# A change to a kernel

A Trainium2 kernel in raw Bass. Each change is traced through the code before it is run; then its result is given, and at the end why.

## The inputs

The reference program's inputs, by name, type and shape:

~~~text
L0_attn_x: float32 [8, 1024, 128]
L0_attn_A_log: float32 [128, 16]
L0_attn_D_param: float32 [128]
L0_attn_Wd: float32 [128, 128]
L0_attn_bd: float32 [128]
L0_attn_WB: float32 [128, 16]
L0_attn_bB: float32 [16]
L0_attn_WC: float32 [128, 16]
L0_attn_bC: float32 [16]
L0_attn_Wr: float32 [128, 4]
L0_attn_br: float32 [4]
L0_attn_up_w: float32 [4, 128, 512]
L0_attn_up_b: float32 [4, 512]
L0_attn_down_w: float32 [4, 512, 128]
L0_attn_down_b: float32 [4, 128]
L0_attn_ln_w: float32 [128]
L0_attn_ln_b: float32 [128]
L0_ffn_w_gate: int32 [384, 128]
L0_ffn_w_up: int32 [384, 128]
L0_ffn_w_down: int32 [128, 384]
~~~

## The kernel

This version passes the check below. Parts that the changes do not touch are left out, as marked.

~~~python
from contextlib import ExitStack
import numpy as np
import concourse.bass as bass
from concourse import mybir
F32 = mybir.dt.float32
F32R = mybir.dt.float32r
BF16 = mybir.dt.bfloat16
I32 = mybir.dt.int32
U32 = mybir.dt.uint32
ALU = mybir.AluOpType
ACT = mybir.ActivationFunctionType
X = mybir.AxisListType.X
NB, L, D = 8, 1024, 128
S = 16
E, F = 4, 512
NF = F // 128
H = 384
NH = H // 128
HALF = 512
NJ = HALF // 128
EPS = 1e-5
INV127 = 1.0 / 127.0
CLIP_B, CLIP_H = 2.0, 100.0
SAFE_B, SAFE_H = 1.98, 90.0
NDECAY, NSTATE, NPROD, NC, NW = 6, 3, 3, 3, 3
ROWS = 128
MAX_BLOCKS = L // ROWS + E - 1
W_DOWN, W_UPB = F, 2 * F
W_COLS = 2 * F + NF
WARM = 26
FIRST, LATE = 8, 9
SETUP = 21
class Chunk:
    def __init__(self, n, b, t0, w, before):
        self.n, self.b, self.t0, self.w = n, b, t0, w
        self.follows = t0 > 0
        self.tiles = w // ROWS
        self.halves = max(1, w // HALF)
        self.hw = min(w, HALF)
# ... lines 40 to 44 left out
        self.halves0 = p.halves0 + p.halves if p else 0
        self.twos0 = p.twos0 + S * (p.halves == 2) if p else 0
        self.blocks0 = p.blocks0 + p.blocks if p else 0
        self.groups0 = p.groups0 + len(p.groups) if p else 0
        self.with_half = [(p.with_half[c] + (p.halves > c)) if p else 0 for c in range(2)]
        self.with_group = [(p.with_group[g] + (len(p.groups) > g)) if p else 0 for g in range(3)]
CHUNKS = []
# ... lines 52 to 54 left out
NCH = len(CHUNKS)
PE_ORDER = [
# ... lines 57 to 76 left out
ACT_ORDER = [
# ... lines 78 to 80 left out
    (0, "decay", 5), (1, "softplus"), (0, "decay", 6), (0, "decay", 7), (-2, "norm", 0, 1), (-2, "x_high", 0),
    (0, "decay", 8), (-2, "x_low", 0), (0, "decay", 9), (-2, "gate", 0, 0), (-2, "gate", 0, 1), (-2, "gate", 0, 2),
    (-1, "router_exp"), (0, "decay", 10), (0, "decay", 11), (-1, "sort_copy", 0), (0, "decay", 12), (-1, "silu", 0),
    (1, "bc_mid"), (-1, "silu", 1), (-1, "result", 0), (-1, "silu", 2), (-1, "sort_copy", 1), (-1, "result", 1),
    (-1, "sort_copy", 2), (1, "widen"), (1, "x_scaled"), (-1, "silu", 3), (-1, "result", 2), (0, "decay", 13),
    (0, "decay", 14), (-2, "norm", 1, 1), (0, "decay", 15), (-1, "result", 3), (-1, "silu", 4), (-2, "norm", 0, 2),
    (-1, "silu", 5), (-1, "result", 4), (-2, "x_high", 1), (-1, "silu", 6), (-2, "x_low", 1), (-1, "result", 5),
    (-2, "gate", 1, 0), (-2, "gate", 1, 1), (-1, "result", 6),
]
DVE_ORDER = [
    (0, "scan", 8), (-2, "ff_mul", 0, 0), (-2, "ff_mul", 0, 1), (1, "b_max"), (0, "scan", 9), (-2, "ff_mul", 0, 2),
    (0, "scan", 10), (1, "bc_low"), (-2, "affine", 1), (-2, "stats", 1, 1), (0, "scan", 11), (1, "bound", 0),
    (-2, "stats", 0, 2), (0, "scan", 12), (0, "scan", 13), (1, "dx"), (1, "bound", 1), (1, "over"),
    (-2, "ff_mul", 1, 0), (-2, "ff_mul", 1, 1), (-1, "router_pick"), (-2, "ff_mul", 1, 2), (0, "scan", 14),
    (1, "flag"), (-2, "stats", 1, 2), (0, "scan", 15), (1, "scan", 0), (1, "scan", 1), (1, "scan", 2),
    (0, "router_shift"), (1, "scan", 3), (0, "slots"), (-1, "combine", 0), (1, "scan", 4), (-1, "stats", 0, 0),
    (1, "scan", 5), (-1, "centre", 0), (1, "scan", 6), (-1, "affine", 0), (-1, "stats", 0, 1), (1, "scan", 7),
    (-1, "combine", 1), (-1, "stats", 1, 0), (-1, "centre", 1), (2, "delta"),
]
POOL_ORDER = [
    (-1, "prod", 12), (-1, "prod", 13), (-1, "prod", 14), (-3, "rstd", 1, 2), (-1, "prod", 15), (0, "prod", 0),
# ... lines 102 to 109 left out
SP_ORDER = [
# ... lines 111 to 117 left out
PE_FIRST = [
]
ACT_FIRST = [
]
DVE_FIRST = [
]
POOL_FIRST = [
]
SP_FIRST = [
]
PE_LAST = [
# ... lines 129 to 134 left out
ACT_LAST = [
# ... lines 136 to 139 left out
    (-1, "gate", 1, 2), (-1, "norm", 0, 2), (-1, "norm", 1, 2),
]
DVE_LAST = [
    (-1, "affine", 1), (-1, "stats", 1, 1), (-1, "ff_mul", 0, 0), (-1, "ff_mul", 0, 1), (-1, "ff_mul", 0, 2),
    (-1, "ff_mul", 1, 0), (-1, "ff_mul", 1, 1), (-1, "ff_mul", 1, 2), (-1, "stats", 0, 2), (-1, "stats", 1, 2),
]
POOL_LAST = [
    (-1, "x_shift", 1), (-2, "rstd", 1, 2), (-1, "gather", 0), (-1, "gather", 1), (-1, "gather", 2),
# ... lines 148 to 150 left out
SP_LAST = [
# ... lines 152 to 160 left out
def ff_bank(c, h):
    return "T" if c.n == NCH - 1 and h == 1 else "D"
# ... lines 163 to 177 left out
def exists(c, task):
# ... lines 179 to 182 left out
        return task[1] < len(c.groups)
    if name in ("scatter", "gather"):
        return task[1] < c.tiles
    if name in ("x_turn", "x_rest", "x_high", "x_low", "ff_up", "gate", "ff_mul", "ff_down", "ff_part", "norm", "stats", "rstd",
                "centre", "affine", "x_shift", "combine", "b_spread", "bound"):
        return task[1] < c.halves
    if name == "spread":
        return task[2] < c.halves
    if name == "warm":
        return c.n == NCH - 1
    return True
def iterations():
    ahead = [t[0] for order in (PE_ORDER, ACT_ORDER, DVE_ORDER, POOL_ORDER, SP_ORDER) for t in order]
    return range(-max(ahead), NCH - min(ahead))
def tasks(first, order, last):
    own = {tuple(t) for t in first} | {(NCH + k, *task) for k, *task in last}
    for n, *task in first:
        yield (CHUNKS[n], *task)
    for i in iterations():
        for ahead, *task in order:
            if 0 <= i + ahead < NCH and exists(CHUNKS[i + ahead], task) and (i + ahead, *task) not in own:
                yield (CHUNKS[i + ahead], *task)
    for k, *task in last:
        yield (CHUNKS[NCH + k], *task)
def count_fills():
    number, so_far = {}, {}
    for c, *task in tasks(PE_FIRST, PE_ORDER, PE_LAST):
        if task[0] not in ("spread", "skip", "add", "ff_part", "warm"):
            for b in banks_of(c, task):
                so_far[b] = so_far.get(b, 0) + 1
                number[b, c.n, tuple(task)] = so_far[b]
    return number
FILLS = count_fills()
def fills(bank, c, task):
    return FILLS[bank, c.n, tuple(task)]
def ssm_moe_ffn_kernel(nc, xT, x, a_log, d_param, wd, bd, wbc, bbc, wr, br, w_pack, biases, aux,
                       ln_w, ln_b, wg, wu, wdn, ident_c, sel_c, rev_c, out):
    ctx = ExitStack()
    with ctx:
        def sb(name, shape, dt=F32):
            return ctx.enter_context(nc.sbuf_tensor(name, shape, dt))
        def pb(name, shape, dt=F32):
            return ctx.enter_context(nc.psum_tensor(name, shape, dt))
        def sem(name):
            return ctx.enter_context(nc.semaphore(name))
# ... lines 228 to 244 left out
        minus_ident = sb("minus_ident", [128, 128], F32R)
        ident127 = sb("ident127", [128, 128])
        selcol = sb("selcol", [128, S])
        sel = sb("sel", [128, S, 128], BF16)
        aux_sb = sb("aux_sb", [128, 129 + L // ROWS + MAX_BLOCKS])
        bias3 = sb("bias3", [96, D], BF16)
        of_block = sb("of_block", [96, 2, MAX_BLOCKS], BF16)
# ... lines 252 to 259 left out
        zb = sb("zb", [D, L])
        sp = sb("sp", [D, L])
        bcf = sb("bcf", [128, L])
        parts = sb("parts", [128, 2, L], BF16)
        bmax = sb("bmax", [128, 2 * NJ], BF16)
        delta = sb("delta", [D, 2, L])
        dx = sb("dx", [D, 2, L])
        dinv = sp
        x_abs = zb
        bnd = sb("bnd", [D, L])
        rest = bnd
        diag = sb("diag", [D, D])
        peak = sb("peak", [D, 4])
        over = sb("over", [D, 4])
# ... lines 274 to 276 left out
        carry = sb("carry", [D, S])
        decay = sb("decay", [D, NDECAY, L])
        state = sb("state", [D, NSTATE, L])
# ... lines 280 to 299 left out
        result = sb("result", [128, MAX_BLOCKS, D])
# ... lines 301 to 311 left out
        rstd = sb("rstd", [128, 2, NJ])
        minus_mean = sb("minus_mean", [128, 2, NJ])
        shift = sb("shift", [128, 2, NJ])
        c_rows = nc.dram_tensor("c_rows", (2, S, L), F32, kind="Internal").ap()
        rows_in = nc.dram_tensor("rows_in", (MAX_BLOCKS * ROWS, D), F32, kind="Internal").ap()
        rows_out = nc.dram_tensor("rows_out", (MAX_BLOCKS * ROWS, D), F32, kind="Internal").ap()
        psB = pb("psB", [D, L])
# ... lines 319 to 331 left out
        xt_in = sem("xt_in")
        out_done = [sem(f"out_done{h}") for h in range(2)]
        parts_high = sem("parts_high")
        rest_ready = sem("rest_ready")
        parts_mid = sem("parts_mid")
        parts_ready = sem("parts_ready")
        c_stored = sem("c_stored")
        softplus_steps = sem("softplus_steps")
# ... lines 340 to 342 left out
        dinv_ready = sem("dinv_ready")
        bnd_ready = sem("bnd_ready")
        flag_steps = sem("flag_steps")
# ... lines 346 to 349 left out
        inp_ready = sem("inp_ready")
        state_ready = sem("state_ready")
        first_scanned = sem("first_scanned")
# ... lines 353 to 355 left out
        slow_steps = sem("slow_steps")
        split_steps = sem("split_steps")
        carried = sem("carried")
        stats_local = sem("stats_local")
        y_copied = sem("y_copied")
        yT_copied = sem("yT_copied")
        router_steps = sem("router_steps")
# ... lines 363 to 373 left out
        stored = sem("stored")
        gathered = [sem(f"gathered{h}") for h in range(2)]
        mixed = [sem(f"mixed{h}") for h in range(2)]
        stats_steps = [sem(f"stats_steps{h}") for h in range(2)]
        rstd_steps = sem("rstd_steps")
        rstd_ready = [sem(f"rstd_ready{h}") for h in range(2)]
        normed = [sem(f"normed{h}") for h in range(2)]
# ... lines 381 to 385 left out
        def wait(eng, s, value):
            if value > 0:
                eng.wait_ge(s, value)
        def tokens(t, c, h):
            return t[:, h * HALF:h * HALF + c.hw]
# ... lines 391 to 393 left out
            def load_c(c, s):
                g = S * c.n + s
                if s == 0:
                    sp_.wait_ge(c_stored, 16 * (c.n + 1))
                wait(sp_, prod_ready, g - NC + 1)
                sp_.dma_start(c_wide[:, g % NC, 0:c.w], c_rows[c.n % 2, s:s + 1, 0:c.w].to_broadcast([D, c.w])
                              ).then_inc(c_in[g % NC], 16)
            def run(c, name, *args):
                n = c.n
                if name == "c":
                    load_c(c, *args)
                if name == "x":
                    for h in range(2):
                        wait(sp_, affined[h], c.with_half[h])
                    sp_.dma_start(xt[:, 0:c.tiles, :], x[c.b, c.t0:c.t0 + c.w, :].rearrange("(j p) d -> p j d", p=ROWS)
                                  ).then_inc(xt_in, 16)
                if name == "xT" and n > 0:
                    wait(sp_, state_ready, S * (c.n - 1))
                    wait(sp_, x_abs_ready, c.n - 1)
                    wait(sp_, skip_summed, c.n - 1)
                    wait(sp_, dx_ready, c.n - 1)
                    sp_.dma_start(xT_sb[:, c.n % 2, 0:c.w], xT[c.b][:, c.t0:c.t0 + c.w]).then_inc(xT_in[c.n % 2], 16)
                if name == "over":
                    sp_.wait_ge(flag_steps, 2 * n + 1)
                    sp_.dma_start(over_row[:, :], over[:, :]).then_inc(over_in, 16)
                if name == "weights":
                    (k,) = args
                    q = c.blocks0 + k
                    if k == 0:
                        sp_.wait_ge(blocks_ready, 2 * c.n + 1)
                    wait(sp_, result_ready, q - NW + 1)
                    e = sp_.value_load(block_expert[0:1, c.n % 2, k:k + 1], min_val=0, max_val=E - 1)
                    sp_.dma_start(weights[:, q % NW, :], w_pack[bass.ds(e, 1), :, :].rearrange("o p w -> p (o w)")
                                  ).then_inc(weights_in[q % NW], 16)
                if name == "rows":
                    sp_.wait_ge(scattered, 16 * (c.tiles0 + c.tiles))
                    wait(sp_, turned, c.groups0)
                    for g, (k0, k1) in enumerate(c.groups):
                        sp_.dma_start(y_sorted[:, k0:k1, :], rows_in.rearrange("(k p) d -> p k d", p=ROWS)[:, k0:k1, :]
                                      ).then_inc(sorted_in[g], 16)
                if name == "store":
                    (g,) = args
                    k0, k1 = c.groups[g]
                    sp_.wait_ge(result_ready, c.blocks0 + k1)
                    if g == 0:
                        wait(sp_, stored, 16 * c.groups0)
                        for h in range(2):
                            wait(sp_, gathered[h], 16 * NJ * c.with_half[h])
                    sp_.dma_start(rows_out.rearrange("(k p) d -> p k d", p=ROWS)[:, k0:k1, :], result[:, k0:k1, :]
                                  ).then_inc(stored, 16)
# ... lines 444 to 476 left out
        def _(pe):
            def spread_b(c, s, h):
                g = S * c.n + s
                p = c if s > 0 else CHUNKS[c.n - 1]
                if h == 0 and g > 0 and p.halves == 2:
                    pe.wait_ge(first_scanned, c.twos0 + s if s > 0 else p.twos0 + S)
                else:
                    wait(pe, state_ready, g)
                if s == 0:
                    pe.wait_ge(parts_ready, c.n + 1)
                    if c.n == 0:
                        pe.wait_ge(setup_dve, SETUP)
                pe.matmul(tokens(psB, c, h), sel[:, s, :], parts[:, c.n % 2, h * HALF:h * HALF + c.hw],
                          start=True, stop=True).then_inc(b_ready, 1)
            def add_turned(c, term, src, first, last, done):
                for j in range(c.tiles):
                    mm = pe.matmul(psY[:, j, :], src[:, j * ROWS:(j + 1) * ROWS], ident[:, :], is_transpose=True,
                                   start=(first and j % NJ == 0), stop=last, skip_group_check=True)
                mm.then_inc(done, 1)
            def add_skip(c):
                wait(pe, y_copied, c.n)
                pe.wait_ge(xT_in[c.n % 2], 16 * (c.n // 2 + 1))
                for j in range(c.tiles):
                    mm = pe.matmul(psY[:, j, :], xT_sb[:, c.n % 2, j * ROWS:(j + 1) * ROWS], diag[:, :],
                                   start=(j % NJ == 0), stop=False, skip_group_check=True)
                mm.then_inc(skip_summed, 1)
            def add_state(c, s):
                g = S * c.n + s
                pe.wait_ge(prod_ready, g + 1)
                add_turned(c, s, prod[:, g % NPROD, :], False, s == S - 1, summed)
            def add_ff(c, h, m):
                u, d = f"U{(m + NH) % 2}", ff_bank(c, h)
                pe.wait_ge(drained[u], fills(u, c, ("ff_up", h, m + NH)))
                for j in range(c.hj):
                    cols = slice(j * 128, (j + 1) * 128)
                    mm = pe.matmul(bank[d][:, cols], hh[:, m, cols], wdn_sb[:, m, :], start=False,
                                   stop=(m == NH - 1), skip_group_check=True)
                if m == NH - 1:
                    mm.then_inc(filled[d], 1)
            def keep_clock(c):
                pe.wait_ge(state_ready, S * (c.n + 1))
                pe.wait_ge(gathered[0], 16 * NJ * (c.with_half[0] + 1))
                for k in range(WARM):
                    pe.matmul(psB[:, 0:HALF], sel[:, 0, :], parts[:, c.n % 2, 0:HALF], start=True, stop=True)
            def fill(b, c, task):
                wait(pe, drained[b], fills(b, c, task) - 1)
            def run(c, name, *args):
# ... lines 524 to 663 left out
                run(*t)
        @block.scalar
        def _(act):
            act.wait_ge(first_in, 16 * FIRST)
            nc.scalar.activation(a_sb[:, :], a_sb[:, :], ACT.Exp).then_inc(setup_act, 1)
            act.wait_ge(setup_act, 1)
            nc.scalar.activation(a_sb[:, :], a_sb[:, :], ACT.Copy, scale=-1.0).then_inc(consts_ready, 1)
            act.wait_ge(consts_ready, 1)
            def run(c, name, *args):
                n = c.n
                w = slice(0, c.w)
                if name == "z_copy":
                    wait(act, flag_steps, 2 * n - 1)
                    for h, u in enumerate(("U0", "U1")[:c.halves]):
                        act.wait_ge(filled[u], fills(u, c, ("z",)))
                        nc.scalar.activation(tokens(zb, c, h), bank[u][:, 0:c.hw], ACT.Identity, bias=bd_sb[:, 0:1]
                                             ).then_inc(drained[u], 1)
                if name == "bc_copy":
# ... lines 682 to 685 left out
                    for h, u in enumerate(("U0", "U1")[:c.halves]):
                        act.wait_ge(filled[u], fills(u, c, ("bc",)))
                        nc.scalar.activation(tokens(bcf, c, h), bank[u][:, 0:c.hw], ACT.Identity, bias=bbc_sb[:, 0:1]
                                             ).then_inc(drained[u], 1)
                    wait(act, b_ready, S * CHUNKS[n - 1].halves0 if n > 0 else 0)
                    wait(act, prod_ready, S * (n - 1))
                    for u in ("U0", "U1")[:c.halves]:
                        act.wait_ge(drained[u], fills(u, c, ("bc",)))
                    nc.scalar.activation(parts[:, n % 2, w], bcf[:, w], ACT.Copy).then_inc(parts_high, 1)
                    act.dma_start(c_rows[n % 2, :, w], bcf[S:2 * S, w]).then_inc(c_stored, 16)
                if name == "bc_mid":
                    act.wait_ge(rest_ready, n + 1)
                    nc.scalar.activation(parts[64:128, n % 2, w], rest[64:128, w], ACT.Copy).then_inc(parts_mid, 1)
                if name == "softplus":
                    wait(act, flag_steps, 2 * n - 1)
                    for u in ("U0", "U1")[:c.halves]:
                        act.wait_ge(drained[u], fills(u, c, ("z",)))
                    nc.scalar.activation(sp[:, w], zb[:, w], ACT.Abs).then_inc(softplus_steps, 1)
# ... lines 704 to 714 left out
                                         ).then_inc(dinv_ready, 1)
                if name == "decay":
                    (s,) = args
                    g = S * n + s
                    act.wait_ge(delta_ready, n + 1)
                    wait(act, state_ready, g - NDECAY + 1)
                    nc.scalar.activation(decay[:, g % NDECAY, w], delta[:, n % 2, w], ACT.Exp, scale=a_sb[:, s:s + 1]
                                         ).then_inc(decay_ready, 1)
# ... lines 723 to 732 left out
                if name == "yT_copy":
                    if n > 0:
                        act.wait_ge(filled["T"], fills("T", CHUNKS[n - 1], ("logits",)))
                    for h, t in enumerate(banks_of(c, ("yT_turn",))):
                        act.wait_ge(filled[t], fills(t, c, ("yT_turn",)))
                        nc.scalar.activation(tokens(yT, c, h), bank[t][:, 0:c.hw], ACT.Copy).then_inc(drained[t], 1)
                        act.wait_ge(drained[t], fills(t, c, ("yT_turn",)))
                        act.sem_inc(yT_copied, 1)
                if name == "router_exp":
                    act.wait_ge(router_steps, 7 * n + 3)
                    nc.scalar.activation(ex[:, 0:c.tiles, :], rs[:, 0:c.tiles, :], ACT.Exp).then_inc(router_exp, 1)
                if name == "sort_copy":
                    (g,) = args
# ... lines 746 to 753 left out
                if name == "silu":
                    (k,) = args
                    q = c.blocks0 + k
                    u = f"U{k % 2}"
                    act.wait_ge(filled[u], fills(u, c, ("up", k)))
                    for f in range(NF):
                        ins = nc.scalar.activation(hid[:, k % 2, f, :], bank[u][:, f * ROWS:(f + 1) * ROWS], ACT.Silu,
                                                   bias=weights[:, q % NW, W_UPB + f:W_UPB + f + 1])
                    ins.then_inc(drained[u], 1)
                if name == "result":
                    (k,) = args
                    (d,) = banks_of(c, ("down", k))
                    act.wait_ge(filled[d], fills(d, c, ("down", k)))
                    wait(act, stored, 16 * c.groups0)
                    nc.scalar.activation(result[:, k, :], bank[d][:, 0:D], ACT.Copy).then_inc(drained[d], 1)
                    act.wait_ge(drained[d], fills(d, c, ("down", k)))
                    act.sem_inc(result_ready, 1)
# ... lines 771 to 802 left out
                if name == "x_low":
                    (h,) = args
                    d = ff_bank(c, h)
                    act.wait_ge(filled[d], fills(d, c, ("x_rest", h)))
                    nc.scalar.activation(x1l[:, 0:c.hw], bank[d][:, 0:c.hw], ACT.Copy).then_inc(drained[d], 1)
                    act.wait_ge(drained[d], fills(d, c, ("x_rest", h)))
                    act.sem_inc(x_low_ready[h], 1)
                if name == "gate":
                    h, m = args
                    u = f"U{m % 2}"
                    if m == 0 and (h > 0 or n > 0):
                        p = (c, h - 1) if h > 0 else (CHUNKS[n - 1], CHUNKS[n - 1].halves - 1)
                        d = ff_bank(*p)
                        act.wait_ge(filled[d], fills(d, p[0], ("ff_down", p[1])))
                    act.wait_ge(filled[u], fills(u, c, ("ff_up", h, m)))
                    nc.scalar.activation(hh[:, m, 0:c.hw], bank[u][:, 0:c.hw], ACT.Silu, scale=INV127
                                         ).then_inc(drained[u], 1)
# ... lines 820 to 823 left out
        def _(dve):
            v = nc.vector
            steps = [0]
            def setup(ins):
                steps[0] += 1
                ins.then_inc(setup_dve, 1)
                dve.wait_ge(setup_dve, steps[0])
# ... lines 831 to 847 left out
            v.memset(peak[:, :], 0.0).then_inc(consts_ready, 1)
            dve.wait_ge(consts_ready, 2)
            v.memset(first_block[:, 0:1], 0.0).then_inc(consts_ready, 1)
            setup(v.tensor_copy(sel[:, :, :], selcol[:, :].rearrange("p (s o) -> p s o", o=1).to_broadcast([128, S, 128])))
            setup(v.tensor_scalar(minus_ident[:, :], ident[:, :], -1.0, None, ALU.mult))
            setup(v.tensor_scalar(ident127[:, :], ident[:, :], 127.0, None, ALU.mult))
            dve.wait_ge(ff_in, 48)
# ... lines 855 to 859 left out
            def wide(t, n, d, partitions=128):
                return t.rearrange("p (n o) -> p n o", o=1).to_broadcast([partitions, n, d])
            def again(t, n, d, partitions=128):
                return t.rearrange("p (o e) -> p o e", o=1).to_broadcast([partitions, n, d])
# ... lines 864 to 881 left out
            def slow_input(c):
                p = psB[:, 0:c.w]
                v.tensor_tensor(p, delta[:, c.n % 2, 0:c.w], p, ALU.mult).then_inc(slow_steps, 1)
                dve.wait_ge(slow_steps, 1)
                v.tensor_scalar(p, p, CLIP_B, -CLIP_B, ALU.min, ALU.max).then_inc(slow_steps, 1)
                dve.wait_ge(slow_steps, 2)
                dve.sem_clear(slow_steps)
                v.tensor_tensor(p, p, xT_sb[:, c.n % 2, 0:c.w], ALU.mult).then_inc(inp_ready, c.halves)
# ... lines 890 to 893 left out
                def step(now, before):
                    if before is None:
                        v.tensor_copy(st[:, now], psB[:, now]).then_inc(slow_steps, 1)
                    else:
                        v.scalar_tensor_tensor(out=st[:, now], in0=a[:, now], scalar=before,
                                               in1=psB[:, now], op0=ALU.mult, op1=ALU.add).then_inc(slow_steps, 1)
                    dve.wait_ge(slow_steps, 1)
                    v.tensor_scalar(st[:, now], st[:, now], CLIP_H, -CLIP_H, ALU.min, ALU.max
                                    ).then_inc(slow_steps, 1)
                    dve.wait_ge(slow_steps, 2)
                    dve.sem_clear(slow_steps)
# ... lines 905 to 910 left out
            def run(c, name, *args):
# ... lines 912 to 918 left out
                if name == "delta":
                    dve.wait_ge(softplus_steps, 3 * (n + 1))
                    wait(dve, decay_ready, S * (n - 1))
                    v.scalar_tensor_tensor(out=delta[:, n % 2, w], in0=zb[:, w], scalar=0.0, in1=sp[:, w],
                                           op0=ALU.max, op1=ALU.add).then_inc(delta_ready, 1)
                if name == "dx":
                    dve.wait_ge(xT_in[n % 2], 16 * (n // 2 + 1))
                    dve.wait_ge(delta_ready, n + 1)
                    v.tensor_tensor(dx[:, n % 2, w], delta[:, n % 2, w], xT_sb[:, n % 2, w], ALU.mult
                                    ).then_inc(dx_ready, 1)
                if name == "bc_low":
                    dve.wait_ge(parts_mid, n + 1)
                    v.tensor_tensor(parts[96:128, n % 2, w], rest[96:128, w], parts[96:128, n % 2, w], ALU.subtract
                                    ).then_inc(parts_ready, 1)
                if name == "bound":
                    (h,) = args
                    dve.wait_ge(delta_ready, n + 1)
                    dve.wait_ge(parts_ready, n + 1)
                    dve.wait_ge(filled["T"], fills("T", c, ("b_spread", h)))
                    dve.wait_ge(bnd_ready, n + 1)
# ... lines 939 to 1033 left out
                if name == "stats":
# ... lines 1035 to 1041 left out
                    else:
                        dve.wait_ge(filled[d], fills(d, c, ("ff_down", h)))
                    wait(dve, rstd_ready[h], 3 * turn + k)
                    for j in range(c.hj):
                        jj = h * NJ + j
                        src = (moe[:, jj, :], attn[:, jj, :], bank[d][:, j * 128:(j + 1) * 128])[k]
                        ins = v.bn_stats(bst[:, h, j, :], src)
                    ins.then_inc(stats_local, 1)
                    dve.wait_ge(stats_local, 1)
                    dve.sem_clear(stats_local)
                    for j in range(c.hj):
                        ins = v.bn_aggr(mv[:, h, j, :], bst[:, h, j, :])
                    ins.then_inc(stats_steps[h], 1)
                if name == "centre":
                    (h,) = args
# ... lines 1057 to 1087 left out
                if name == "scan":
# ... lines 1089 to 1095 left out
                    with dve.If(clips[0] > 0):
                        dve.wait_ge(b_ready, spreads + c.halves)
                        slow_input(c)
                        dve.wait_ge(decay_ready, g + 1)
                        dve.wait_ge(inp_ready, spreads + c.halves)
                        slow_scan(c, s)
                    with dve.Else():
                        for h in range(c.halves):
                            dve.wait_ge(b_ready, spreads + h + 1)
                            v.tensor_tensor(tokens(psB, c, h), dx[:, n % 2, h * HALF:h * HALF + c.hw], tokens(psB, c, h),
                                            ALU.mult).then_inc(inp_ready, 1)
                        dve.wait_ge(decay_ready, g + 1)
                        for h in range(c.halves):
                            t0 = h * HALF
                            before = state[:, g % NSTATE, t0 - 1:t0] if h else carry[:, s:s + 1] if c.follows else 0.0
                            dve.wait_ge(inp_ready, spreads + h + 1)
                            if h:
                                dve.wait_ge(first_scanned, c.twos0 + s + 1)
                            v.tensor_tensor_scan(state[:, g % NSTATE, t0:t0 + c.hw], decay[:, g % NDECAY, t0:t0 + c.hw],
                                                 tokens(psB, c, h), before, ALU.mult, ALU.add
                                                 ).then_inc(first_scanned if h + 1 < c.halves else state_ready, 1)
                    dve.nop()
                    if n + 1 < NCH and CHUNKS[n + 1].follows:
                        dve.wait_ge(state_ready, g + 1)
                        v.tensor_copy(carry[:, s:s + 1], state[:, g % NSTATE, c.w - 1:c.w])
            clips = [None]
            for t in tasks(DVE_FIRST, DVE_ORDER, DVE_LAST):
                run(*t)
        @block.gpsimd
        def _(pool):
            g_ = nc.gpsimd
            def run(c, name, *args):
                n = c.n
                w = slice(0, c.w)
                if name == "prod":
                    (s,) = args
                    g = S * n + s
                    if g == 0:
                        pool.wait_ge(setup_dve, SETUP)
                    pool.wait_ge(state_ready, g + 1)
                    pool.wait_ge(c_in[g % NC], 16 * (g // NC + 1))
                    wait(pool, summed, g - NPROD + 1)
                    g_.tensor_tensor(prod[:, g % NPROD, w], state[:, g % NSTATE, w], c_wide[:, g % NC, w], ALU.mult
                                     ).then_inc(prod_ready, 1)
                if name == "bc_rest":
                    pool.wait_ge(parts_high, n + 1)
                    wait(pool, flag_steps, 2 * n - 1)
                    g_.tensor_tensor(rest[:, w], bcf[:, w], parts[:, n % 2, w], ALU.subtract).then_inc(rest_ready, 1)
                if name == "bound_input":
                    pool.wait_ge(x_abs_ready, n + 1)
                    pool.wait_ge(dinv_ready, n + 1)
                    pool.wait_ge(parts_ready, n + 1)
                    g_.tensor_tensor(bnd[:, w], dinv[:, w], x_abs[:, w], ALU.mult).then_inc(bnd_ready, 1)
                if name == "scatter":
                    (j,) = args
                    if j == 0:
                        pool.wait_ge(zeroed, 32)
                        pool.wait_ge(slots_ready, n + 1)
                        pool.wait_ge(y_copied, n + 1)
                        for m in range(3):
                            wait(pool, sorted_in[m], 16 * c.with_group[m])
                        wait(pool, scattered, 16 * c.tiles0)
                    g_.indirect_dma_start(rows_in, bass.IndirectOffsetOnAxis(slot[:, n % 2, j:j + 1].bitcast(U32), 0),
# ... lines 1159 to 1200 left out
def kernel(**inputs):
# ... lines 1202 to 1205 left out
    wb, wc = a["attn_WB"], a["attn_WC"]
    none = np.zeros((D, 32), wb.dtype)
    pad = np.zeros(32, wb.dtype)
    bcb = np.concatenate([a["attn_bB"], a["attn_bC"]])
    sel = np.zeros((128, S), np.float32)
    for row in (0, 64, 96):
        sel[row:row + S] = np.eye(S, dtype=np.float32)
    up_w, down_w = a["attn_up_w"], a["attn_down_w"]
    w_pack = np.concatenate([
        up_w, down_w.reshape(E, NF, 128, D).transpose(0, 2, 1, 3).reshape(E, 128, NF * D),
        a["attn_up_b"].reshape(E, NF, 128).transpose(0, 2, 1),
    ], axis=2)
# ... lines 1218 to 1220 left out
        np.broadcast_to(np.arange(MAX_BLOCKS, dtype=np.float32), (128, MAX_BLOCKS)),
        np.where(np.arange(128) % 32 < E, np.arange(128) % 32, -1).astype(np.float32).reshape(128, 1),
    ], axis=1)
    arrays = {
        "xT": x.transpose(0, 2, 1), "x": x, "a_log": a["attn_A_log"], "d_param": a["attn_D_param"].reshape(D, 1),
        "wd": a["attn_Wd"], "bd": a["attn_bd"].reshape(D, 1),
        "wbc": np.concatenate([wb, wc, none, wb, wc, wb, wc], axis=1),
        "bbc": np.concatenate([bcb, pad, bcb, bcb]).reshape(128, 1),
        "wr": a["attn_Wr"], "br": a["attn_br"].reshape(1, E), "w_pack": w_pack,
        "biases": a["attn_down_b"], "aux": aux,
        "ln_w": a["attn_ln_w"].reshape(1, D),
# ... lines 1232 to 1236 left out
    feed, args = {}, []
    for name, v in arrays.items():
        v = np.ascontiguousarray(v)
        feed[f"in_{name}"] = v
        args.append(nc.dram_tensor(f"in_{name}", v.shape, mybir.dt.from_np(v.dtype), kind="ExternalInput").ap())
    out = nc.dram_tensor("out", (NB, L, D), F32, kind="ExternalOutput").ap()
# ... lines 1243 to 1246 left out
~~~

## The check

Each version is built for the chip and then run in the instruction-level simulator with its race detector on. The run must end, and the outputs must be finite and agree with the reference within bounds. A version can fail by a data race, a semaphore race, a deadlock, NaN or inf, wrong values, a read of memory that it has not written, or a refusal by the build. The simulator fills memory that was never written with NaN and refuses most reads of bytes that still belong to an earlier tile.

## Change 1, to the kernel above

~~~diff
--- before.py
+++ after.py
@@ -28,6 +28,7 @@
 W_DOWN, W_UPB = F, 2 * F
 W_COLS = 2 * F + NF
 WARM = 26
+EXP_LN = "natural_log_exp_and_others"
 FIRST, LATE = 8, 9
 SETUP = 21
 class Chunk:
@@ -88,14 +89,14 @@
     (-2, "gate", 1, 0), (-2, "gate", 1, 1), (-1, "result", 6),
 ]
 DVE_ORDER = [
-    (0, "scan", 8), (-2, "ff_mul", 0, 0), (-2, "ff_mul", 0, 1), (1, "b_max"), (0, "scan", 9), (-2, "ff_mul", 0, 2),
-    (0, "scan", 10), (1, "bc_low"), (-2, "affine", 1), (-2, "stats", 1, 1), (0, "scan", 11), (1, "bound", 0),
-    (-2, "stats", 0, 2), (0, "scan", 12), (0, "scan", 13), (1, "dx"), (1, "bound", 1), (1, "over"),
-    (-2, "ff_mul", 1, 0), (-2, "ff_mul", 1, 1), (-1, "router_pick"), (-2, "ff_mul", 1, 2), (0, "scan", 14),
-    (1, "flag"), (-2, "stats", 1, 2), (0, "scan", 15), (1, "scan", 0), (1, "scan", 1), (1, "scan", 2),
-    (0, "router_shift"), (1, "scan", 3), (0, "slots"), (-1, "combine", 0), (1, "scan", 4), (-1, "stats", 0, 0),
-    (1, "scan", 5), (-1, "centre", 0), (1, "scan", 6), (-1, "affine", 0), (-1, "stats", 0, 1), (1, "scan", 7),
-    (-1, "combine", 1), (-1, "stats", 1, 0), (-1, "centre", 1), (2, "delta"),
+    (0, "scan", 8), (0, "scan_rest", 8), (-2, "ff_mul", 0, 0), (-2, "ff_mul", 0, 1), (1, "b_max"), (0, "scan", 9), (0, "scan_rest", 9), (-2, "ff_mul", 0, 2),
+    (0, "scan", 10), (0, "scan_rest", 10), (-2, "affine", 1), (-2, "stats", 1, 1), (-2, "aggr", 1, 1), (0, "scan", 11), (0, "scan_rest", 11), (1, "bound", 0),
+    (-2, "stats", 0, 2), (-2, "aggr", 0, 2), (0, "scan", 12), (0, "scan_rest", 12), (0, "scan", 13), (0, "scan_rest", 13), (1, "dx"), (1, "bound", 1), (1, "over"),
+    (-2, "ff_mul", 1, 0), (-2, "ff_mul", 1, 1), (-1, "router_pick"), (-2, "ff_mul", 1, 2), (0, "scan", 14), (0, "scan_rest", 14),
+    (1, "flag"), (-2, "stats", 1, 2), (-2, "aggr", 1, 2), (0, "scan", 15), (0, "scan_rest", 15), (1, "scan", 0), (1, "scan_rest", 0), (1, "scan", 1), (1, "scan_rest", 1), (1, "scan", 2), (1, "scan_rest", 2),
+    (0, "router_shift"), (1, "scan", 3), (1, "scan_rest", 3), (0, "slots"), (-1, "combine", 0), (1, "scan", 4), (1, "scan_rest", 4), (-1, "stats", 0, 0), (-1, "aggr", 0, 0),
+    (1, "scan", 5), (1, "scan_rest", 5), (-1, "centre", 0), (1, "scan", 6), (1, "scan_rest", 6), (-1, "affine", 0), (-1, "stats", 0, 1), (-1, "aggr", 0, 1), (1, "scan", 7), (1, "scan_rest", 7),
+    (-1, "combine", 1), (-1, "stats", 1, 0), (-1, "aggr", 1, 0), (-1, "centre", 1), (2, "delta"),
 ]
 POOL_ORDER = [
     (-1, "prod", 12), (-1, "prod", 13), (-1, "prod", 14), (-3, "rstd", 1, 2), (-1, "prod", 15), (0, "prod", 0),
@@ -140,8 +141,8 @@
     (-1, "gate", 1, 2), (-1, "norm", 0, 2), (-1, "norm", 1, 2),
 ]
 DVE_LAST = [
-    (-1, "affine", 1), (-1, "stats", 1, 1), (-1, "ff_mul", 0, 0), (-1, "ff_mul", 0, 1), (-1, "ff_mul", 0, 2),
-    (-1, "ff_mul", 1, 0), (-1, "ff_mul", 1, 1), (-1, "ff_mul", 1, 2), (-1, "stats", 0, 2), (-1, "stats", 1, 2),
+    (-1, "affine", 1), (-1, "stats", 1, 1), (-1, "aggr", 1, 1), (-1, "ff_mul", 0, 0), (-1, "ff_mul", 0, 1), (-1, "ff_mul", 0, 2),
+    (-1, "ff_mul", 1, 0), (-1, "ff_mul", 1, 1), (-1, "ff_mul", 1, 2), (-1, "stats", 0, 2), (-1, "aggr", 0, 2), (-1, "stats", 1, 2), (-1, "aggr", 1, 2),
 ]
 POOL_LAST = [
     (-1, "x_shift", 1), (-2, "rstd", 1, 2), (-1, "gather", 0), (-1, "gather", 1), (-1, "gather", 2),
@@ -183,11 +184,13 @@
         return task[1] < len(c.groups)
     if name in ("scatter", "gather"):
         return task[1] < c.tiles
-    if name in ("x_turn", "x_rest", "x_high", "x_low", "ff_up", "gate", "ff_mul", "ff_down", "ff_part", "norm", "stats", "rstd",
+    if name in ("x_turn", "x_rest", "x_high", "x_low", "ff_up", "gate", "ff_mul", "ff_down", "ff_part", "norm", "stats", "aggr", "rstd",
                 "centre", "affine", "x_shift", "combine", "b_spread", "bound"):
         return task[1] < c.halves
     if name == "spread":
         return task[2] < c.halves
+    if name == "scan_rest":
+        return c.halves == 2
     if name == "warm":
         return c.n == NCH - 1
     return True
@@ -245,7 +248,7 @@
         minus_ident = sb("minus_ident", [128, 128], F32R)
         ident127 = sb("ident127", [128, 128])
         selcol = sb("selcol", [128, S])
-        sel = sb("sel", [128, S, 128], BF16)
+        sel = sb("sel", [128, S], F32R)
         aux_sb = sb("aux_sb", [128, 129 + L // ROWS + MAX_BLOCKS])
         bias3 = sb("bias3", [96, D], BF16)
         of_block = sb("of_block", [96, 2, MAX_BLOCKS], BF16)
@@ -260,7 +263,7 @@
         zb = sb("zb", [D, L])
         sp = sb("sp", [D, L])
         bcf = sb("bcf", [128, L])
-        parts = sb("parts", [128, 2, L], BF16)
+        parts = sb("parts", [128, 2, L], F32R)
         bmax = sb("bmax", [128, 2 * NJ], BF16)
         delta = sb("delta", [D, 2, L])
         dx = sb("dx", [D, 2, L])
@@ -333,7 +336,6 @@
         out_done = [sem(f"out_done{h}") for h in range(2)]
         parts_high = sem("parts_high")
         rest_ready = sem("rest_ready")
-        parts_mid = sem("parts_mid")
         parts_ready = sem("parts_ready")
         c_stored = sem("c_stored")
         softplus_steps = sem("softplus_steps")
@@ -356,7 +358,6 @@
         slow_steps = sem("slow_steps")
         split_steps = sem("split_steps")
         carried = sem("carried")
-        stats_local = sem("stats_local")
         y_copied = sem("y_copied")
         yT_copied = sem("yT_copied")
         router_steps = sem("router_steps")
@@ -374,6 +375,7 @@
         stored = sem("stored")
         gathered = [sem(f"gathered{h}") for h in range(2)]
         mixed = [sem(f"mixed{h}") for h in range(2)]
+        sampled = [sem(f"sampled{h}") for h in range(2)]
         stats_steps = [sem(f"stats_steps{h}") for h in range(2)]
         rstd_steps = sem("rstd_steps")
         rstd_ready = [sem(f"rstd_ready{h}") for h in range(2)]
@@ -486,7 +488,7 @@
                     pe.wait_ge(parts_ready, c.n + 1)
                     if c.n == 0:
                         pe.wait_ge(setup_dve, SETUP)
-                pe.matmul(tokens(psB, c, h), sel[:, s, :], parts[:, c.n % 2, h * HALF:h * HALF + c.hw],
+                pe.matmul(tokens(psB, c, h), sel[:, s:s + 1].to_broadcast([128, 128]), parts[:, c.n % 2, h * HALF:h * HALF + c.hw],
                           start=True, stop=True).then_inc(b_ready, 1)
             def add_turned(c, term, src, first, last, done):
                 for j in range(c.tiles):
@@ -517,7 +519,7 @@
                 pe.wait_ge(state_ready, S * (c.n + 1))
                 pe.wait_ge(gathered[0], 16 * NJ * (c.with_half[0] + 1))
                 for k in range(WARM):
-                    pe.matmul(psB[:, 0:HALF], sel[:, 0, :], parts[:, c.n % 2, 0:HALF], start=True, stop=True)
+                    pe.matmul(psB[:, 0:HALF], sel[:, 0:1].to_broadcast([128, 128]), parts[:, c.n % 2, 0:HALF], start=True, stop=True)
             def fill(b, c, task):
                 wait(pe, drained[b], fills(b, c, task) - 1)
             def run(c, name, *args):
@@ -664,6 +666,12 @@
                 run(*t)
         @block.scalar
         def _(act):
+            table = ["exp"]
+            nc.scalar.preload_act_table_set(EXP_LN)
+            def exp_table():
+                if table[0] != "exp":
+                    nc.scalar.preload_act_table_set(EXP_LN)
+                    table[0] = "exp"
             act.wait_ge(first_in, 16 * FIRST)
             nc.scalar.activation(a_sb[:, :], a_sb[:, :], ACT.Exp).then_inc(setup_act, 1)
             act.wait_ge(setup_act, 1)
@@ -695,8 +703,9 @@
                     act.dma_start(c_rows[n % 2, :, w], bcf[S:2 * S, w]).then_inc(c_stored, 16)
                 if name == "bc_mid":
                     act.wait_ge(rest_ready, n + 1)
-                    nc.scalar.activation(parts[64:128, n % 2, w], rest[64:128, w], ACT.Copy).then_inc(parts_mid, 1)
+                    nc.scalar.activation(parts[64:96, n % 2, w], rest[64:96, w], ACT.Copy).then_inc(parts_ready, 1)
                 if name == "softplus":
+                    exp_table()
                     wait(act, flag_steps, 2 * n - 1)
                     for u in ("U0", "U1")[:c.halves]:
                         act.wait_ge(drained[u], fills(u, c, ("z",)))
@@ -715,6 +724,7 @@
                                          ).then_inc(dinv_ready, 1)
                 if name == "decay":
                     (s,) = args
+                    exp_table()
                     g = S * n + s
                     act.wait_ge(delta_ready, n + 1)
                     wait(act, state_ready, g - NDECAY + 1)
@@ -739,6 +749,7 @@
                         act.wait_ge(drained[t], fills(t, c, ("yT_turn",)))
                         act.sem_inc(yT_copied, 1)
                 if name == "router_exp":
+                    exp_table()
                     act.wait_ge(router_steps, 7 * n + 3)
                     nc.scalar.activation(ex[:, 0:c.tiles, :], rs[:, 0:c.tiles, :], ACT.Exp).then_inc(router_exp, 1)
                 if name == "sort_copy":
@@ -756,6 +767,7 @@
                     q = c.blocks0 + k
                     u = f"U{k % 2}"
                     act.wait_ge(filled[u], fills(u, c, ("up", k)))
+                    table[0] = "silu"
                     for f in range(NF):
                         ins = nc.scalar.activation(hid[:, k % 2, f, :], bank[u][:, f * ROWS:(f + 1) * ROWS], ACT.Silu,
                                                    bias=weights[:, q % NW, W_UPB + f:W_UPB + f + 1])
@@ -809,6 +821,7 @@
                     act.sem_inc(x_low_ready[h], 1)
                 if name == "gate":
                     h, m = args
+                    table[0] = "silu"
                     u = f"U{m % 2}"
                     if m == 0 and (h > 0 or n > 0):
                         p = (c, h - 1) if h > 0 else (CHUNKS[n - 1], CHUNKS[n - 1].halves - 1)
@@ -848,7 +861,7 @@
             v.memset(peak[:, :], 0.0).then_inc(consts_ready, 1)
             dve.wait_ge(consts_ready, 2)
             v.memset(first_block[:, 0:1], 0.0).then_inc(consts_ready, 1)
-            setup(v.tensor_copy(sel[:, :, :], selcol[:, :].rearrange("p (s o) -> p s o", o=1).to_broadcast([128, S, 128])))
+            setup(v.tensor_copy(sel[:, :], selcol[:, :]))
             setup(v.tensor_scalar(minus_ident[:, :], ident[:, :], -1.0, None, ALU.mult))
             setup(v.tensor_scalar(ident127[:, :], ident[:, :], 127.0, None, ALU.mult))
             dve.wait_ge(ff_in, 48)
@@ -926,10 +939,6 @@
                     dve.wait_ge(delta_ready, n + 1)
                     v.tensor_tensor(dx[:, n % 2, w], delta[:, n % 2, w], xT_sb[:, n % 2, w], ALU.mult
                                     ).then_inc(dx_ready, 1)
-                if name == "bc_low":
-                    dve.wait_ge(parts_mid, n + 1)
-                    v.tensor_tensor(parts[96:128, n % 2, w], rest[96:128, w], parts[96:128, n % 2, w], ALU.subtract
-                                    ).then_inc(parts_ready, 1)
                 if name == "bound":
                     (h,) = args
                     dve.wait_ge(delta_ready, n + 1)
@@ -1046,9 +1055,10 @@
                         jj = h * NJ + j
                         src = (moe[:, jj, :], attn[:, jj, :], bank[d][:, j * 128:(j + 1) * 128])[k]
                         ins = v.bn_stats(bst[:, h, j, :], src)
-                    ins.then_inc(stats_local, 1)
-                    dve.wait_ge(stats_local, 1)
-                    dve.sem_clear(stats_local)
+                    ins.then_inc(sampled[h], 1)
+                if name == "aggr":
+                    h, k = args
+                    dve.wait_ge(sampled[h], 3 * c.with_half[h] + k + 1)
                     for j in range(c.hj):
                         ins = v.bn_aggr(mv[:, h, j, :], bst[:, h, j, :])
                     ins.then_inc(stats_steps[h], 1)
@@ -1105,19 +1115,32 @@
                             v.tensor_tensor(tokens(psB, c, h), dx[:, n % 2, h * HALF:h * HALF + c.hw], tokens(psB, c, h),
                                             ALU.mult).then_inc(inp_ready, 1)
                         dve.wait_ge(decay_ready, g + 1)
-                        for h in range(c.halves):
-                            t0 = h * HALF
-                            before = state[:, g % NSTATE, t0 - 1:t0] if h else carry[:, s:s + 1] if c.follows else 0.0
-                            dve.wait_ge(inp_ready, spreads + h + 1)
-                            if h:
-                                dve.wait_ge(first_scanned, c.twos0 + s + 1)
-                            v.tensor_tensor_scan(state[:, g % NSTATE, t0:t0 + c.hw], decay[:, g % NDECAY, t0:t0 + c.hw],
-                                                 tokens(psB, c, h), before, ALU.mult, ALU.add
-                                                 ).then_inc(first_scanned if h + 1 < c.halves else state_ready, 1)
+                        dve.wait_ge(inp_ready, spreads + 1)
+                        before = carry[:, s:s + 1] if c.follows else 0.0
+                        v.tensor_tensor_scan(state[:, g % NSTATE, 0:c.hw], decay[:, g % NDECAY, 0:c.hw],
+                                             tokens(psB, c, 0), before, ALU.mult, ALU.add
+                                             ).then_inc(first_scanned if c.halves == 2 else state_ready, 1)
                     dve.nop()
-                    if n + 1 < NCH and CHUNKS[n + 1].follows:
-                        dve.wait_ge(state_ready, g + 1)
-                        v.tensor_copy(carry[:, s:s + 1], state[:, g % NSTATE, c.w - 1:c.w])
+                    if c.halves == 1:
+                        keep_state(c, s)
+                if name == "scan_rest":
+                    (s,) = args
+                    g = S * n + s
+                    with dve.If(clips[0] > 0):
+                        dve.nop()
+                    with dve.Else():
+                        dve.wait_ge(inp_ready, S * c.halves0 + s * c.halves + 2)
+                        dve.wait_ge(first_scanned, c.twos0 + s + 1)
+                        v.tensor_tensor_scan(state[:, g % NSTATE, HALF:c.w], decay[:, g % NDECAY, HALF:c.w],
+                                             tokens(psB, c, 1), state[:, g % NSTATE, HALF - 1:HALF], ALU.mult, ALU.add
+                                             ).then_inc(state_ready, 1)
+                    dve.nop()
+                    keep_state(c, s)
+            def keep_state(c, s):
+                g = S * c.n + s
+                if c.n + 1 < NCH and CHUNKS[c.n + 1].follows:
+                    dve.wait_ge(state_ready, g + 1)
+                    v.tensor_copy(carry[:, s:s + 1], state[:, g % NSTATE, c.w - 1:c.w])
             clips = [None]
             for t in tasks(DVE_FIRST, DVE_ORDER, DVE_LAST):
                 run(*t)
@@ -1140,7 +1163,7 @@
                 if name == "bc_rest":
                     pool.wait_ge(parts_high, n + 1)
                     wait(pool, flag_steps, 2 * n - 1)
-                    g_.tensor_tensor(rest[:, w], bcf[:, w], parts[:, n % 2, w], ALU.subtract).then_inc(rest_ready, 1)
+                    g_.tensor_tensor(rest[:, w], bcf[:, w], parts[:, n % 2, w].bitcast(F32), ALU.subtract).then_inc(rest_ready, 1)
                 if name == "bound_input":
                     pool.wait_ge(x_abs_ready, n + 1)
                     pool.wait_ge(dinv_ready, n + 1)
@@ -1208,7 +1231,7 @@
     pad = np.zeros(32, wb.dtype)
     bcb = np.concatenate([a["attn_bB"], a["attn_bC"]])
     sel = np.zeros((128, S), np.float32)
-    for row in (0, 64, 96):
+    for row in (0, 64):
         sel[row:row + S] = np.eye(S, dtype=np.float32)
     up_w, down_w = a["attn_up_w"], a["attn_down_w"]
     w_pack = np.concatenate([
@@ -1224,8 +1247,8 @@
     arrays = {
         "xT": x.transpose(0, 2, 1), "x": x, "a_log": a["attn_A_log"], "d_param": a["attn_D_param"].reshape(D, 1),
         "wd": a["attn_Wd"], "bd": a["attn_bd"].reshape(D, 1),
-        "wbc": np.concatenate([wb, wc, none, wb, wc, wb, wc], axis=1),
-        "bbc": np.concatenate([bcb, pad, bcb, bcb]).reshape(128, 1),
+        "wbc": np.concatenate([wb, wc, none, wb, wc, none], axis=1),
+        "bbc": np.concatenate([bcb, pad, bcb, pad]).reshape(128, 1),
         "wr": a["attn_Wr"], "br": a["attn_br"].reshape(1, E), "w_pack": w_pack,
         "biases": a["attn_down_b"], "aux": aux,
         "ln_w": a["attn_ln_w"].reshape(1, D),
~~~

### Trace

1. The hunks, in the diff's order.
 - `EXP_LN` is a string constant.
 - `DVE_ORDER` drops `(1, "bc_low")`, puts a `scan_rest` after each `scan`, and puts an `aggr` after each `stats`. `DVE_LAST` gains three `aggr`.
 - `exists` gains `aggr` (by half) and `scan_rest` (only if `c.halves == 2`).
 - `sel` becomes F32R `[128, S]`, and `parts` becomes F32R.
 - Semaphores `parts_mid` and `stats_local` go, and `sampled[0..1]` arrive.
 - `spread_b` and `keep_clock` take `sel[:, s:s+1].to_broadcast([128, 128])` as stationary operand.
 - ScalarE gains table preloads. `bc_mid` covers partitions 64:96 and increments `parts_ready`.
 - The `sel` set-up copy shrinks, and the `bc_low` body goes.
 - `stats` splits into `stats` and `aggr`. `scan` splits into `scan` and `scan_rest`, with `keep_state`.
 - `bc_rest` bitcasts `parts` to F32. The host's `sel`, `wbc` and `bbc` lose the third copy.

2. Space and semaphores. `parts` goes from 2·1024·2 = 4096 to 8192 bytes per partition. `sel` goes from 16·128·2 = 4096 to 64 bytes. Net growth is 64 bytes, so no total is needed. Two semaphores leave and two come.

3. Is every row of `parts` written before PE reads it? `bc_copy` writes all 128 partitions from `bcf`. Then `bc_rest` writes `rest = bcf - parts`, and `bc_mid` overwrites 64:96 with that residue. Host columns are 16+16+32+16+16+32 = 128, and the biases are 32+32+32+32 = 128. Rows 96:128 therefore hold 0 weights and 0 bias, and host `sel` is zero there. For a given s, `sel` is 1 at row s and row 64+s. The product is high(B) + residue(B), and row 64+s repeats B because the second `wb` starts at 64. Two terms instead of three suffice if F32R keeps at least as many bits as bf16, and the type is a 4-byte one; the Trainium skill does not give its mantissa width. The arithmetic is consistent.

4. Are the new matmul operands legal? Stationary and moving are both F32R, so dtypes match. Both tiles are declared F32R and written through that dtype: `sel` by `tensor_copy`, `parts` by two ACT Copies. The stationary operand has partition step one row and a later step 0 of 128; the moving operand has at most 512 columns; the output is one 2 KiB bank per half. The skill's PSUM page limits one matmul output to one bank, and 512 fp32 fill exactly one. In broadcast, lhsT[k, m] = sel[k, s] for every m, which equals the old materialised `sel[:, s, :]`. On Pool, the bitcast keeps 4-byte elements, so the shape is unchanged. Operands hold up.

5. `parts_ready` moves from DVE to ACT. Does anything lose its ordering? Its printed waiters are `spread_b` (`c.n + 1`), `bound` and `bound_input`. There is still one increment per chunk, now on the completion of the last write to `parts`. `rest` is `bnd`, and `bound_input` overwrites `bnd` after `parts_ready`. The remaining reader of `rest`, `bc_mid`, has finished by then, and the other old reader, `bc_low`, is gone. The Pool read of the whole `parts` in `bc_rest` precedes `rest_ready`, which `bc_mid` waits on, so the overwrite of 64:96 cannot meet that read. The later rewrite of slot n % 2 is held by `b_ready` and `prod_ready`. The body of `b_max` is left out; whether it reads `parts` cannot be seen.

6. Could removing `bc_low` leave a cycle? ACT's `bc_mid` waits only on `rest_ready` (Pool), which waits on `parts_high` (ACT, earlier) and `flag_steps` of the previous chunk. DVE now waits less. For chunk 0, `bound` at i = -1 waits `parts_ready` 1, which ACT gives at its own i = -1. No new edge into DVE appears.

7. `stats`/`aggr` counts. In one iteration i, half 0 sees k=2 of chunk i-2, then k=0 and k=1 of chunk i-1. Half 1 sees k=1 and k=2 of i-2, then k=0 of i-1. Each half therefore runs k = 0, 1, 2 chunk by chunk. First chunk: waits `sampled[0]` ≥ 1, 2, 3. A chunk after four having that half: 13, 14, 15. The last chunk's k=2 follows from `DVE_LAST`, with stats and aggr paired. Each `stats` increments once, through its last `bn_stats`, so the values match.

8. Can `bst` or `mv` be overwritten too soon? Every `aggr` stands directly behind its own `stats`. The next `stats` of that half waits `rstd_ready[h]` ≥ `3 * turn + k`; the computation of `turn` is left out, but that line is unchanged. That wait covers the previous `aggr` through `stats_steps`, and the current `aggr` inherits it for `mv`. Both halves have separate semaphores, and no clear remains to race. This closes.

9. `scan` then `scan_rest`, two halves. Take s = 0 of the first two-half chunk with `halves0 = 0`, `twos0 = 0`. `scan` issues two multiplies, giving `inp_ready` 1 and 2; it waits `inp_ready` ≥ 1, scans 0:512 and increments `first_scanned` to 1. `scan_rest` waits `inp_ready` ≥ 2, `first_scanned` ≥ 1, reads `state[..., 511:512]`, scans 512:1024 and increments `state_ready` to g + 1. At s = 15: `inp_ready` ≥ 32, `first_scanned` ≥ 16. `spreads` is defined in left-out lines; the printed 'spreads + h + 1' agrees with S·halves0 + s·halves if it is that sum. PE's wait `c.twos0 + s` for the next first half is still met by the first scan.

10. One-half chunk: `state_ready` is incremented directly, `scan_rest` does not exist, and `keep_state` runs in `scan`. With two halves `keep_state` runs after the second scan. In both cases it waits `state_ready` ≥ g + 1 before copying, so carry reads finished data. The `carry` reader comes a whole chunk later on the same engine, at the same place as before.

11. Slow branch: `slow_scan` is partly left out and unchanged; it covered the full chunk before. `scan_rest` takes a `nop` under the same `clips[0]`. Could `clips[0]` change in between? Every `scan_rest` directly follows its `scan`, so no. `keep_state` is defined after `run` but before the loop calls it, so the closure resolves.

12. Table preloads. `table` starts as "exp" with a preload ahead of the first Exp. Silu tasks mark "silu", and the next softplus, decay or router_exp reloads. The skill's ScalarE page states that `natural_log_exp_and_others` holds exp and ln and that copy, identity and abs are in every set, so fillers between are safe. Silu's own load is left to the build. No memory or semaphore is touched.

13. Weighing. Nothing traced gives a race, a miscount or a missing writer. The residual risk is unseen code (`b_max`, `b_spread`) meeting F32R `parts`, and the build's view of a step-0 F32R stationary operand. The riskiest new access is PE's read of `parts[64:96]`, closed by `bc_mid`'s `.then_inc(parts_ready, 1)` with `pe.wait_ge(parts_ready, c.n + 1)`. The forecast is a pass.

Verdict before the run: it passes the check (chance of passing: 82 in 100).

### Result

The version passed the check.

## Why change 1 passed

A near version failed with a data race:

~~~text
RaceCondition: Serialization hazard (Pool instruction with Q7 core 0 reading SBUF partitions 64-79 then Pool instruction with Q7 core 4 reading SBUF partitions 64-79): the earlier instruction is Pool instruction #6 and engine Pool is only synchronized with Pool instructions through #4 when the current instruction issues; two Q7 cores both reading, or both writing, the same 16 SBUF partitions at the same time can corrupt data and hang the Pool engine (seen on trn2 hardware). Make the Pool engine wait for the earlier instruction's completion before it issues the current one.
Earlier instruction:
[cut]
~~~

From that version to this one (the hunks that bear on the fault; 11 others are left out):

~~~diff
--- before.py
+++ after.py
@@ -83,5 +83,5 @@
     (0, "decay", 8), (-2, "x_low", 0), (0, "decay", 9), (-2, "gate", 0, 0), (-2, "gate", 0, 1), (-2, "gate", 0, 2),
     (-1, "router_exp"), (0, "decay", 10), (0, "decay", 11), (-1, "sort_copy", 0), (0, "decay", 12), (-1, "silu", 0),
-    (-1, "silu", 1), (-1, "result", 0), (-1, "silu", 2), (-1, "sort_copy", 1), (-1, "result", 1),
+    (1, "bc_mid"), (-1, "silu", 1), (-1, "result", 0), (-1, "silu", 2), (-1, "sort_copy", 1), (-1, "result", 1),
     (-1, "sort_copy", 2), (1, "widen"), (1, "x_scaled"), (-1, "silu", 3), (-1, "result", 2), (0, "decay", 13),
     (0, "decay", 14), (-2, "norm", 1, 1), (0, "decay", 15), (-1, "result", 3), (-1, "silu", 4), (-2, "norm", 0, 2),
@@ -269,4 +271,5 @@
         x_abs = zb
         bnd = sb("bnd", [D, L])
+        rest = bnd
         diag = sb("diag", [D, D])
         peak = sb("peak", [D, 4])
@@ -333,4 +336,5 @@
         out_done = [sem(f"out_done{h}") for h in range(2)]
         parts_high = sem("parts_high")
+        rest_ready = sem("rest_ready")
         parts_ready = sem("parts_ready")
         c_stored = sem("c_stored")
@@ -698,4 +702,7 @@
                     nc.scalar.activation(parts[:, n % 2, w], bcf[:, w], ACT.Copy).then_inc(parts_high, 1)
                     act.dma_start(c_rows[n % 2, :, w], bcf[S:2 * S, w]).then_inc(c_stored, 16)
+                if name == "bc_mid":
+                    act.wait_ge(rest_ready, n + 1)
+                    nc.scalar.activation(parts[64:96, n % 2, w], rest[64:96, w], ACT.Copy).then_inc(parts_ready, 1)
                 if name == "softplus":
                     exp_table()
@@ -1142,10 +1163,10 @@
                 if name == "bc_rest":
                     pool.wait_ge(parts_high, n + 1)
-                    g_.tensor_tensor(parts[64:96, n % 2, w], bcf[64:96, w], parts[64:96, n % 2, w].bitcast(F32), ALU.subtract
-                                     ).then_inc(parts_ready, 1)
+                    wait(pool, flag_steps, 2 * n - 1)
+                    g_.tensor_tensor(rest[:, w], bcf[:, w], parts[:, n % 2, w].bitcast(F32), ALU.subtract).then_inc(rest_ready, 1)
                 if name == "bound_input":
                     pool.wait_ge(x_abs_ready, n + 1)
                     pool.wait_ge(dinv_ready, n + 1)
-                    wait(pool, flag_steps, 2 * n - 1)
+                    pool.wait_ge(parts_ready, n + 1)
                     g_.tensor_tensor(bnd[:, w], dinv[:, w], x_abs[:, w], ALU.mult).then_inc(bnd_ready, 1)
                 if name == "scatter":
~~~

The place where it could most easily have broken is `bc_rest` on Pool. Only rows 64 to 95 of the residue are used, yet the line subtracts over all partitions: `g_.tensor_tensor(rest[:, w], bcf[:, w], parts[:, n % 2, w].bitcast(F32), ALU.subtract)`. ScalarE's `bc_mid` then takes `parts[64:96, n % 2, w], rest[64:96, w]`.

The near version did the slice on Pool: `parts[64:96, n % 2, w], bcf[64:96, w]`. Pool cores count from the operand's start partition, so core 0 reads 64-79 there. In a full-width instruction such as `prod` or `bound_input`, 64-79 belong to core 4. That is the pair of cores in the message. The earlier instruction, #6, has core 0 on 64-79, so its operand starts at partition 64, as only the sliced `bc_rest` does among the printed Pool lines; the later one is a full-width Pool instruction which the message as printed does not name. Pool was synchronized only through #4.

The rule, from the message, is that two cores may not both read, or both write, the same 16 partitions at once; the later instruction must wait for the earlier. Here the printed Pool `tensor_tensor` operands all start at partition 0, so each 16-partition group stays with one core. `rest_ready` and `parts_ready` order the hand-over to ScalarE and back. Whether a chip run passes: not run.

The trace in hindsight. The forecast was right. One condition is too weak: step 3 lets two terms replace three if F32R keeps at least as many bits as bf16. With no more bits per term than bf16, two terms would hold less of B than the old three, so F32R has to keep more; the pass shows only that its width is enough for the bounds of the check. Recounted: net growth 8192 - 4096 + 64 - 4096 = 64 bytes; `sampled` 13, 14, 15 after four chunks; `inp_ready` 0 + 15·2 + 2 = 32 and `first_scanned` 16.

Steps 3 and 5 decided it for data and ordering: the two-term sum and the `rest_ready`/`parts_ready` chain. The trace never asked which Pool core serves which partitions; step 4 looks only at the bitcast in `bc_rest`, so the risk the near version met was not closed.

Steps 5, 8, 9 and 11 lean on left-out lines (`b_max`, `turn`, `spreads`, `slow_scan`). The pass settles, for build and simulator, the doubts over the step-0 F32R stationary operand and over `b_max` and `b_spread` meeting F32R `parts`.

To carry over. When a Pool compute instruction is narrowed to a partition slice, or a slice is moved onto Pool, count the Q7 cores from the operand's start partition and compare them with the neighbouring Pool instructions on the same partitions; where the cores differ, look for a wait on the earlier one's completion.
